# A change to a kernel

A Trainium2 kernel in raw Bass. Each change is traced through the code before it is run; then its result is given, and at the end why.

## The inputs

From the reference program:

~~~python
kernel_name = 'mk_perceiver_d1_seqx_r4_4f2611'
~~~

The reference program's inputs, by name, type and shape:

~~~text
x: float32 [32, 64, 256]
ctx_1024: float32 [32, 1601, 256]
L0_xattn_W_Q: float32 [256, 256]
L0_xattn_b_Q: float32 [256]
L0_xattn_W_K: float32 [256, 256]
L0_xattn_b_K: float32 [256]
L0_xattn_W_V: float32 [256, 256]
L0_xattn_b_V: float32 [256]
L0_xattn_W_O: float32 [256, 256]
L0_xattn_b_O: float32 [256]
L0_attn_time_decay: float32 [256]
L0_attn_time_first: float32 [256]
L0_attn_time_shift: float32 [1, 1, 256]
L0_attn_Wk: float32 [256, 256]
L0_attn_Wv: float32 [256, 256]
L0_attn_Wr: float32 [256, 256]
L0_attn_Wck: float32 [1024, 256]
L0_attn_Wcv: float32 [256, 1024]
L0_attn_Wcr: float32 [256, 256]
L0_attn_ln1_w: float32 [256]
L0_attn_ln1_b: float32 [256]
L0_attn_ln2_w: float32 [256]
L0_attn_ln2_b: float32 [256]
L0_ffn_fast_b: float32 [16, 16]
L0_ffn_w_fc: float32 [1024, 256]
L0_ffn_w_proj: float32 [256, 1024]
L0_ffn_u: float32 [1024, 16]
L0_ffn_v: float32 [16, 256]
L0_ffn_gate: float32 []
~~~

## The kernel

This version passes the check below. Parts that the changes do not touch are left out, as marked.

~~~python
from contextlib import ExitStack
import concourse.bass as bass
from concourse import mybir
F32 = mybir.dt.float32
F16 = mybir.dt.float16
ALU = mybir.AluOpType
ACT = mybir.ActivationFunctionType
AX = mybir.AxisListType
P = 128
NB, TQ, D = 32, 64, 256
NKEY = 1601
NH, DK = 16, 16
# ... lines 13 to 20 left out
TOK = NB * TQ
NTT = TOK // P
EPS = 1e-5
# ... lines 24 to 35 left out
def key_side_order():
# ... lines 37 to 41 left out
    early, after = 4, 2
# ... lines 43 to 62 left out
    kind, _, j = NUMBERED[m % len(NUMBERED)]
# ... lines 64 to 68 left out
def in_slots():
# ... lines 70 to 72 left out
    done = 0.0
# ... lines 74 to 92 left out
        def sb(name, shape, dt=F32):
            return st.enter_context(nc.sbuf_tensor(name, shape, dt))
# ... lines 95 to 111 left out
def setup_block(nc, x, wq, bq, wk, bk, wv, bv, ident_in, half_in, q_rows,
                ident, ident16, half, halfq, ones, xN, wkh, wkl, wvh, wvl, bq_c, bk_c, bv_c):
    NQ = TOK // 512
    with ExitStack() as st:
        def sb(name, shape, dt):
            return st.enter_context(nc.sbuf_tensor(name, shape, dt))
# ... lines 118 to 123 left out
        mv = sb("mv", [P, NTT, 2], F32)
        power = sb("power", [P, NTT], F32)
        veps = sb("veps", [P, NTT], F32)
        rstd = sb("rstd", [P, NTT], F32)
# ... lines 128 to 136 left out
        stat, aggr, eps_in, rstd_in, normed = sem("stat"), sem("aggr"), sem("eps_in"), sem("rstd_in"), sem("normed")
# ... lines 138 to 237 left out
def attention_block(nc, ctx_in, q_rows, ident, ident16, half, ones, wkh, wkl, wvh, wvl, bk_c, bv_c, combT):
    with ExitStack() as st:
        def sb(name, shape, dt):
            return st.enter_context(nc.sbuf_tensor(name, shape, dt))
# ... lines 242 to 282 left out
        with nc.Block() as block:
# ... lines 284 to 326 left out
            def _(pool):
                def sums(b):
                    for t in range(1, KT):
# ... lines 330 to 337 left out
                        else:
                            pool.wait_ge(acc_done, b.total(KT - 1, t - 1))
                            pool.tensor_tensor(a, a, PR[p_buf(b, t)][0:r, :], ALU.add).then_inc(acc_done, 1)
# ... lines 341 to 349 left out
            def _(act):
# ... lines 351 to 357 left out
                def key_use(q, r, n):
# ... lines 359 to 369 left out
                    if kind == "K":
# ... lines 371 to 373 left out
                        act.activation(Kh[:, o, 512 * g:512 * g + GW[g]], bank[:, 0:GW[g]], ACT.Identity,
                                       bias=bk_c[:, o:o + 1]).then_inc(k_high, 1)
                    else:
# ... lines 377 to 381 left out
                        act.copy(V[q.par][0:r, 2 * u:2 * u + nt, :],
                                 bank[0:r, 0:D * nt].rearrange("p (t d) -> p t d", t=nt)).then_inc(out_ring["V"], 1)
                def step(b, q, r):
                    for t in range(KT):
# ... lines 386 to 390 left out
                        for j in (2 * t, 2 * t + 1):
                            act.wait_ge(scored, b.total(2 * KT, j + 1))
                            act.activation(PR[p_buf(b, t)][0:m, 512 * (j % 2):512 * (j % 2) + 512], sc[j % SC][0:m, :],
                                           ACT.Exp).then_inc(exped, 1)
# ... lines 395 to 416 left out
            def _(dve):
                def split(q, g):
                    w = slice(512 * g, 512 * g + GW[g])
                    dve.wait_ge(ctx_high, q.total(NG, g + 1))
                    dve.tensor_tensor(cTl[q.par][:, :, w], ctxT[q.par][:, :, w], cTh[q.par][:, :, w],
                                      ALU.subtract).then_inc(ctx_split, 1)
                def key_use(q, r, n):
# ... lines 424 to 427 left out
                    if kind == "K":
# ... lines 429 to 434 left out
                        dve.scalar_tensor_tensor(Kl[:, o, w], bank[:, 0:GW[g]], bk_c[:, o:o + 1], Kh[:, o, w],
                                                 ALU.add, ALU.subtract).then_inc(out_ring["K"], 1)
                    elif kind == "B":
                        p, g = a
                        dve.wait_ge(in_ring["B"], q.total(COUNT["B"], j + 1))
                        dve.tensor_reduce(mx[:, p, g:g + 1], bank[:, :], AX.X, ALU.max).then_inc(out_ring["B"], 1)
                    elif kind == "R":
                        h, = a
                        dve.wait_ge(in_ring["R"], q.total(COUNT["R"], j + 1))
                        dve.tensor_reduce(mx[:, 4 * h:4 * h + 4, NG - 1],
                                          bank[:, 0:4 * KLAST].rearrange("p (a k) -> p a k", a=4),
                                          AX.X, ALU.max).then_inc(out_ring["R"], 1)
                        if h == 1:
# ... lines 448 to 451 left out
                            dve.tensor_reduce(nmx[:, :], mx[:, :, :], AX.X, ALU.max, negate=True).then_inc(maxed, 1)
                            dve.wait_ge(maxed, q.total(3, 1))
                            dve.tensor_scalar(mparts[:, :, 0], nmx[:, :], MSC, None, ALU.mult).then_inc(maxed, 1)
                            dve.wait_ge(maxed, q.total(3, 2))
                            dve.scalar_tensor_tensor(mparts[:, :, 1], nmx[:, :], MSC, mparts[:, :, 0],
                                                     ALU.mult, ALU.subtract).then_inc(maxed, 1)
# ... lines 458 to 464 left out
                def finish(b):
# ... lines 466 to 468 left out
                    dve.tensor_scalar(s_sel[:], out_ps[:, 1, :, 0:TQ], half[:, 0:1], None, ALU.mult).then_inc(outed, 1)
                    dve.tensor_scalar(o_sel[:], out_ps[:, 0, :, 0:TQ], half[:, 0:1], None, ALU.mult).then_inc(outed, 1)
                    dve.wait_ge(outed, b.total(8, 1))
                    dve.scalar_tensor_tensor(s_all[:], out_ps[:, 1, :, TQ:P], half[:, 1:2], s_sel[:],
                                             ALU.mult, ALU.add).then_inc(outed, 1)
                    dve.wait_ge(outed, b.total(8, 2))
                    dve.scalar_tensor_tensor(o_all[:], out_ps[:, 0, :, TQ:P], half[:, 1:2], o_sel[:],
                                             ALU.mult, ALU.add).then_inc(outed, 1)
                    dve.wait_ge(outed, b.total(8, 3))
                    dve.reciprocal(s_inv[:], s_all[:]).then_inc(outed, 1)
                    dve.wait_ge(outed, b.total(8, 5))
                    dve.tensor_tensor(o_nrm[:], o_all[:], s_inv[:], ALU.mult).then_inc(outed, 1)
                    dve.wait_ge(outed, b.total(8, 6))
                    for c in range(NC):
                        dve.tensor_scalar(combT[:, c, bass.ds(b.n * TQ, TQ)], o_nrm[:, c, :], bv_c[:, c:c + 1],
                                          None, ALU.add).then_inc(outed, 1)
# ... lines 485 to 511 left out
            def _(pe):
                def key_use(q, r, n):
# ... lines 514 to 535 left out
                    elif kind == "V":
                        u, = a
                        ch, cl = cTh[q.par], cTl[q.par]
                        for i in range(2):
# ... lines 540 to 544 left out
                            for c in range(NC):
                                for ct, wt in ((ch, wvh), (ch, wvl), (cl, wvh)):
                                    last = pe.matmul(bank[0:r, D * i:D * i + D], ct[:, c, w], wt[:, c, :],
                                                     start=(c == 0 and ct is ch and wt is wvh),
                                                     stop=(c == NC - 1 and ct is cl))
# ... lines 550 to 602 left out
                def step(prev, b, q, r):
                    for t in range(KT):
                        scores(b, t)
                        uses = SLOTS[t] if q is not None else []
                        first = (len(uses) + 1) // 2
                        for n in uses[:first]:
                            key_use(q, r, n)
                        if t == 0 and prev is not None:
# ... lines 611 to 613 left out
                        for n in uses[first:]:
                            key_use(q, r, n)
                    products(b, KT - 1)
                    if q is not None:
# ... lines 618 to 629 left out
                with pe.Fori(0, (NB - 4) // 2) as k:
# ... lines 631 to 636 left out
GTOK = 256
NS = 2
NGT = TOK // GTOK // NS
GTT = GTOK // P
GB = GTOK // TQ
HID = 1024
NHC = HID // P
NHP = NHC // 2
TRING = 4
TUSES = ([("O", 0), ("Z1", 0), ("X", 0), ("X", 1), ("X", 2), ("Y", 0), ("Z2", 0), ("CR", 0)]
         + [("CK", i) for i in range(NHP)] + [("CV", 0), ("Z3", 0)]
         + [("FC", i) for i in range(NHP)] + [("FP", 0)])
TKINDS = ["O", "Z1", "X", "Y", "Z2", "CR", "CK", "CV", "Z3", "FC", "FP"]
# ... lines 650 to 655 left out
def tail_block(nc, w, out, ident, xN, combT):
    with ExitStack() as st:
        def sb(name, shape, dt=F32):
            return st.enter_context(nc.sbuf_tensor(name, shape, dt))
        def both(name, shape):
            return [sb(f"{name}_{s}", shape) for s in range(NS)]
        def sem(name):
            return st.enter_context(nc.semaphore(name))
        def sems(name):
            return [sem(f"{name}_{s}") for s in range(NS)]
        wo = sb("wo", [P, NC, D])
        wkvr = sb("wkvr", [P, 3, NC, D])
        wcr = sb("wcr", [P, NC, D])
        wck = sb("wck", [P, NC, HID])
        wcv = sb("wcv", [P, NHC, D])
        wfc = sb("wfc", [P, NC, HID])
        wfp = sb("wfp", [P, NHC, D])
        bo_row = sb("bo_row", [P, D])
        cols = sb("cols", [P, 6, NC])
        low_u = sb("low_u", [16, HID])
        low_v = sb("low_v", [16, D])
        fast = sb("fast", [16, 16])
        gate = sb("gate", [16, 1])
        mix = sb("mix", [16, HID])
        ps = [st.enter_context(nc.psum_tensor(f"tps{i}", [P, 512], F32)) for i in range(NS * TRING)]
        weights_in = sem("weights_in")
        weight_block(nc, w, ident, ps, weights_in, wo, wkvr, wcr, wck, wcv, wfc, wfp, bo_row, cols,
# ... lines 683 to 692 stand in the diff
        rw = lT
        rl = [[aT[s], sT[s]] for s in range(NS)]
        cr, crs, cri = ([a[s][:, :, :] for s in range(NS)] for a in (eT, mT, pT))
        bb = both("bb", [P, NC, GTOK])
        nT = both("nT", [P, NC, GTOK])
        low = sb("low", [P, NC, GTOK])
        dd = both("dd", [P, 2, NC, GTOK])
        ee = both("ee", [P, 2, NC, GTOK])
        hid = both("hid", [P, NHC, GTOK])
# ... lines 702 to 713 stand in the diff
            return a[:, :].rearrange("p (n d) -> p n d", n=2)
        def flat(a):
# ... lines 716 to 727 stand in the diff
            def _(sp):
                def store(s, g):
                    sp.wait_ge(free[s]["FP"], g + 1)
                    sp.dma_start(out[bass.ds((NS * g + s) * GTT, GTT), :, :].rearrange("n p d -> p n d"),
                                 res[s][:]).then_inc(stored[s], 16)
                store(0, 0)
                with sp.Fori(1, NGT) as g:
                    store(1, g - 1)
                    store(0, g)
                store(1, NGT - 1)
                for s in range(NS):
                    sp.wait_ge(stored[s], 16 * NGT + 16)
            @block.gpsimd
            def _(pool):
# ... lines 742 to 784 stand in the diff
                    act.wait_ge(full[s][kind], TCOUNT[kind] * g + j + 1)
                    return bank(s, kind, j)
                def affine(s, g, kind, k):
                    b = take(s, g, kind)
                    for c in range(NC):
# ... lines 790 to 797 stand in the diff
                    act.wait_ge(wkv[s], NWKV * g + after)
                    act.activation(ee[s][:], dd[s][:], ACT.Exp).then_inc(exps[s], 1)
# ... lines 800 to 853 stand in the diff
                    dve.wait_ge(ln_stat[s], (NLN * g + k + 1) * GTT)
                    even, odd = stats[s][:, :, 1:3], stats[s][:, :, 4:6]
                    dve.tensor_tensor(m[:, 0, :], even[:, :, 0], odd[:, :, 0], ALU.add).then_inc(ln_aggr[s], 1)
                    dve.tensor_tensor(m[:, 1, :], even[:, :, 0], odd[:, :, 0], ALU.subtract).then_inc(ln_aggr[s], 1)
                    dve.tensor_tensor(m[:, 2, :], even[:, :, 1], odd[:, :, 1], ALU.add).then_inc(ln_aggr[s], 1)
                    dve.wait_ge(ln_aggr[s], (NLN * g + k) * NAG + 3)
                    dve.tensor_scalar(m[:, 3, :], m[:, 0, :], 0.5, None, ALU.mult).then_inc(ln_aggr[s], 1)
                    dve.tensor_tensor(m[:, 4, :], m[:, 1, :], m[:, 1, :], ALU.mult).then_inc(ln_aggr[s], 1)
                    dve.wait_ge(ln_aggr[s], (NLN * g + k) * NAG + 5)
# ... lines 863 to 885 stand in the diff
                def time_mix(s, g):
                    d, h = steps(dT[s]), steps(hT[s])
                    dve.wait_ge(free[s]["Z1"], NC * g + NC)
                    dve.tensor_tensor(d[:, :, 1:TQ], h[:, :, 1:TQ], h[:, :, 0:TQ - 1], ALU.subtract).then_inc(shifted[s], 1)
                    for c in range(NC):
# ... lines 891 to 904 stand in the diff
                    da, db, t = steps(dd[s][:, 0, :, :]), dd[s][:, 1, :, :], steps(top[s])
                    dve.wait_ge(free[s]["X"], 3 * g + 1)
                    dve.tensor_tensor_scan(flat(top[s]), flat(low), flat(kT[s]), 0.0, ALU.min, ALU.max).then_inc(wkv[s], 1)
                    did(s, g, 1)
                    dve.tensor_tensor(da[:, :, 1:TQ], t[:, :, 0:TQ - 1], t[:, :, 1:TQ], ALU.subtract).then_inc(wkv[s], 1)
                    dve.tensor_scalar(da[:, :, 0:1], t[:, :, 0:1], -1.0, None, ALU.mult).then_inc(wkv[s], 1)
                    dve.tensor_tensor(db, kT[s][:], top[s][:], ALU.subtract).then_inc(wkv[s], 1)
                def sum_scan(s, g):
                    ea, eb = ee[s][:, 0, :, :], ee[s][:, 1, :, :]
                    dve.wait_ge(exps[s], NEXP * g + 1)
                    dve.tensor_tensor(steps(eb)[:, :, 0:1], steps(eb)[:, :, 0:1], steps(ea)[:, :, 0:1],
                                      ALU.add).then_inc(wkv[s], 1)
                    did(s, g, 5)
                    dve.memset(steps(ea)[:, :, 0:1], 0.0).then_inc(wkv[s], 1)
                    did(s, g, 6)
                    dve.tensor_tensor_scan(flat(sT[s]), flat(ea), flat(eb), 0.0, ALU.mult, ALU.add).then_inc(wkv[s], 1)
                def log_before(s, g):
                    da, db = dd[s][:, 0, :, :], dd[s][:, 1, :, :]
                    dve.wait_ge(exps[s], NEXP * g + 2)
                    dve.tensor_tensor(steps(bb[s])[:, :, 1:TQ], steps(top[s])[:, :, 0:TQ - 1],
                                      steps(lT[s])[:, :, 0:TQ - 1], ALU.add).then_inc(wkv[s], 1)
                    did(s, g, 8)
                    dve.tensor_tensor(pT[s][:], bb[s][:], kT[s][:], ALU.max).then_inc(wkv[s], 1)
                    did(s, g, 9)
                    dve.tensor_tensor(da, bb[s][:], pT[s][:], ALU.subtract).then_inc(wkv[s], 1)
                    dve.tensor_tensor(db, kT[s][:], pT[s][:], ALU.subtract).then_inc(wkv[s], 1)
                def value_scan(s, g):
                    da, db = dd[s][:, 0, :, :], dd[s][:, 1, :, :]
                    ea, eb = ee[s][:, 0, :, :], ee[s][:, 1, :, :]
                    dve.wait_ge(exps[s], NEXP * g + 3)
                    dve.tensor_tensor(mT[s][:], eb, vT[s][:], ALU.mult).then_inc(wkv[s], 1)
                    dve.memset(steps(ea)[:, :, 0:1], 0.0).then_inc(wkv[s], 1)
                    did(s, g, 13)
                    dve.tensor_tensor_scan(flat(aT[s]), flat(ea), flat(mT[s]), 0.0, ALU.mult, ALU.add).then_inc(wkv[s], 1)
                    for c in range(NC):
                        dve.scalar_tensor_tensor(pT[s][:, c, :], kT[s][:, c, :], cols[:, 5, c:c + 1], bb[s][:, c, :],
                                                 ALU.add, ALU.max).then_inc(wkv[s], 1)
                    did(s, g, 16)
                    dve.tensor_tensor(da, bb[s][:], pT[s][:], ALU.subtract).then_inc(wkv[s], 1)
                    for c in range(NC):
                        dve.scalar_tensor_tensor(db[:, c, :], kT[s][:, c, :], cols[:, 5, c:c + 1], pT[s][:, c, :],
                                                 ALU.add, ALU.subtract).then_inc(wkv[s], 1)
                def quotient(s, g):
                    ea, eb = ee[s][:, 0, :, :], ee[s][:, 1, :, :]
                    dve.wait_ge(exps[s], NEXP * g + 4)
                    dve.tensor_tensor(steps(nT[s])[:, :, 1:TQ], steps(ea)[:, :, 1:TQ], steps(aT[s])[:, :, 0:TQ - 1],
                                      ALU.mult).then_inc(wkv[s], 1)
                    dve.tensor_tensor(mT[s][:], eb, vT[s][:], ALU.mult).then_inc(wkv[s], 1)
                    dve.tensor_tensor(sT[s][:], ea, eb, ALU.add).then_inc(wkv[s], 1)
                    did(s, g, 21)
# ... lines 955 to 1016 stand in the diff
                    before = tail_before(kind, j)
                    if before:
                        k, m = before
# ... lines 1020 to 1039 stand in the diff
                    for i in range(2):
                        for c in range(NC):
# ... lines 1042 to 1056 stand in the diff
                            last = pe.transpose(b[:, D * n + P * c:D * n + P * c + P], rw[s][:, c, P * n:P * n + P], ident[:])
                    last.then_inc(full[s]["Y"], 1)
                def channel_keys(s, g):
                    pe.wait_ge(mixed[s], 4 * g + 4)
                    by_tokens(s, g, "CR", xT[s], wcr, NC)
                    for i in range(NHP):
                        by_channels(s, g, "CK", i, wck, 2 * i, xT[s])
                def channel_values(s, g):
                    pe.wait_ge(squared[s], 2 * NHP * g + NHP)
                    by_tokens(s, g, "CV", hid[s], wcv, NHC)
                def feed_in(s, g):
# ... lines 1068 to 1100 stand in the diff
    with ExitStack() as st:
        def sem(name):
            return st.enter_context(nc.semaphore(name))
        def sb(name, shape):
            return st.enter_context(nc.sbuf_tensor(name, shape, F32))
        shapes = [(NHC, D), (NC, HID)]
        nat = [sb(f"nat{m}", [P, r, n]) for m, (r, n) in enumerate(shapes)]
        u1 = [sb(f"u1{m}", [P, r, n]) for m, (r, n) in enumerate(shapes)]
        u2 = [sb(f"u2{m}", [P, r, n]) for m, (r, n) in enumerate(shapes)]
        mean = [sb(f"mean{m}", [P, r]) for m, (r, n) in enumerate(shapes)]
        scale = [sb(f"scale{m}", [P, r]) for m, (r, n) in enumerate(shapes)]
        inv = [sb(f"inv{m}", [P, r]) for m, (r, n) in enumerate(shapes)]
        nat_in, low_in, terned, turned, kept, low_ps, low_kept, biased = (
            sem("nat_in"), sem("low_in"), sem("terned"), sem("w_turned"), sem("w_kept"), sem("low_ps"),
            sem("low_kept"), sem("biased"))
        with nc.Block() as block:
            @block.sync
            def _(sp):
                sp.dma_start(nat[0][:], w["w_fc"].rearrange("(r p) n -> p r n", p=P)).then_inc(nat_in, 16)
                sp.dma_start(nat[1][:], w["w_proj"].rearrange("(r p) n -> p r n", p=P)).then_inc(nat_in, 16)
                for dst, name in ((low_u, "u_T"), (low_v, "v"), (fast, "fast_b"), (gate, "gate"), (bo_row, "b_o")):
                    sp.dma_start(dst[:], w[name]).then_inc(low_in, 16)
                sp.dma_start(wo[:], w["w_o"].rearrange("(c p) n -> p c n", p=P)).then_inc(weights_in, 16)
                for m, name in enumerate(("wk_T", "wv_T", "wr_T")):
                    sp.dma_start(wkvr[:, m, :, :], w[name].rearrange("(c p) n -> p c n", p=P)).then_inc(weights_in, 16)
# ... lines 1126 to 1131 left out
            def _(pool):
                pool.wait_ge(low_in, 16 * 5)
                for n in range(NTT):
                    pool.tensor_tensor(xN[:, n, :], xN[:, n, :], bo_row[:], ALU.add).then_inc(biased, 1)
            @block.vector
            def _(dve):
                dve.wait_ge(nat_in, 32)
                done = 0
                for m, (r, n) in enumerate(shapes):
                    dve.tensor_reduce(mean[m][:], nat[m][:], AX.X, ALU.add, apply_absolute_value=True).then_inc(terned, 1)
                    dve.wait_ge(terned, done + 1)
                    dve.tensor_scalar(scale[m][:], mean[m][:], 1.0 / n, 1e-5, ALU.mult, ALU.max).then_inc(terned, 1)
                    dve.wait_ge(terned, done + 2)
                    dve.reciprocal(inv[m][:], scale[m][:]).then_inc(terned, 1)
                    dve.wait_ge(terned, done + 3)
                    for i in range(r):
                        dve.tensor_scalar(u1[m][:, i, :], nat[m][:, i, :], inv[m][:, i:i + 1], -1.0,
                                          ALU.mult, ALU.max).then_inc(terned, 1)
                    dve.wait_ge(terned, done + 3 + r)
                    dve.tensor_scalar(u2[m][:], u1[m][:], 1.0, MAGIC, ALU.min, ALU.add).then_inc(terned, 1)
                    dve.wait_ge(terned, done + 4 + r)
                    dve.scalar_tensor_tensor(u1[m][:], u2[m][:], MAGIC, nat[m][:], ALU.subtract,
                                             ALU.subtract).then_inc(terned, 1)
                    dve.wait_ge(terned, done + 5 + r)
                    dve.tensor_tensor(u2[m][:], u1[m][:], nat[m][:], ALU.add).then_inc(terned, 1)
                    dve.wait_ge(terned, done + 6 + r)
                    for i in range(r):
                        dve.tensor_scalar(u1[m][:, i, :], u2[m][:, i, :], scale[m][:, i:i + 1], None,
                                          ALU.mult).then_inc(terned, 1)
                    done += 6 + 2 * r
                dve.wait_ge(low_in, 16 * 5)
                for i in range(2):
                    dve.wait_ge(low_ps, i + 1)
                    dve.tensor_scalar(mix[:, 512 * i:512 * i + 512], ps[i][0:16, :], gate[:, 0:1], None,
                                      ALU.mult).then_inc(low_kept, 1)
                for b in range(4):
# ... lines 1168 to 1170 left out
                    dve.tensor_tensor(wfc[:, k, 512 * i:512 * i + 512], ps[b][:, :],
                                      wfc[:, k, 512 * i:512 * i + 512], ALU.add).then_inc(low_kept, 1)
            @block.scalar
            def _(act):
# ... lines 1175 to 1178 left out
                for b in range(4):
                    act.wait_ge(turned, 4 + b + 1)
                    act.copy(wfp[:, 2 * b:2 * b + 2, :],
                             ps[4 + b][:, :].rearrange("p (h d) -> p h d", h=2)).then_inc(kept, 1)
            @block.tensor
            def _(pe):
# ... lines 1185 to 1193 left out
                pe.wait_ge(terned, 6 + 2 * NHC)
# ... lines 1195 to 1199 left out
                pe.wait_ge(terned, 12 + 2 * NHC + 2 * NC)
                for b in range(4):
                    pe.wait_ge(kept, b + 1)
                    for h in range(2):
                        for o in range(NC):
                            last = pe.transpose(ps[4 + b][:, D * h + P * o:D * h + P * o + P],
                                                u1[1][:, o, P * (2 * b + h):P * (2 * b + h) + P], ident[:])
                    last.then_inc(turned, 1)
def kernel(**inputs):
# ... lines 1209 to 1217 left out
    first = (_np.arange(P) % 32 < DK).astype(_np.float32)
    data = {
# ... lines 1220 to 1222 left out
        "half": _np.stack([first, 1 - first], axis=1),
        "w_q": a["L0_xattn_W_Q"], "w_k": a["L0_xattn_W_K"], "w_v": a["L0_xattn_W_V"], "w_o": a["L0_xattn_W_O"],
        "b_q": columns(a["L0_xattn_b_Q"]), "b_k": columns(a["L0_xattn_b_K"]), "b_v": columns(a["L0_xattn_b_V"]),
        "b_o": _np.ascontiguousarray(_np.broadcast_to(a["L0_xattn_b_O"], (P, D))),
        "wk_T": turned("L0_attn_Wk"), "wv_T": turned("L0_attn_Wv"), "wr_T": turned("L0_attn_Wr"),
        "wcr_T": turned("L0_attn_Wcr"), "wck_T": turned("L0_attn_Wck"), "wcv_T": turned("L0_attn_Wcv"),
        "cols": _np.ascontiguousarray(_np.stack(
            [columns(a["L0_attn_" + n].reshape(D)) for n in
# ... lines 1231 to 1238 left out
    out = nc.dram_tensor("out_dram", (NTT, P, D), F32, kind="ExternalOutput").ap()
# ... lines 1240 to 1242 left out
~~~

## The check

Each version is built for the chip and then run in the instruction-level simulator with its race detector on. The run must end, and the outputs must be finite and agree with the reference within bounds. A version can fail by a data race, a semaphore race, a deadlock, NaN or inf, wrong values, a read of memory that it has not written, or a refusal by the build. The simulator fills memory that was never written with NaN and refuses most reads of bytes that still belong to an earlier tile.

## Change 1, to the kernel above

~~~diff
--- before.py
+++ after.py
@@ -683,10 +683,13 @@
                      low_u, low_v, fast, gate, mix, xN)
         x1, y, z, y2, xy, x2, res = (both(n, [P, GTT, D]) for n in ("x1", "y", "z", "y2", "xy", "x2", "res"))
         stats = both("tstats", [P, GTT, 6])
-        mv = both("tmv", [P, 6, GTT])
+        mv = both("tmv", [P, 7, GTT])
         veps = both("tveps", [P, GTT])
         rstd = both("trstd", [P, GTT])
+        rn = both("rn", [P, 4, GTT])
         power = sb("tpower", [P, GTT])
+        eps_t = sb("eps_t", [P, GTT])
+        one = sb("one", [P, 1])
         hT, dT, xT, kT, vT, eT = (both(n, [P, NC, GTOK]) for n in ("hT", "dT", "xT", "kT", "vT", "eT"))
         top, sT, lT, pT, aT, mT = (both(n, [P, NC, GTOK]) for n in ("top", "sT", "lT", "pT", "aT", "mT"))
         cb = kT
@@ -702,12 +705,12 @@
         full = [{k: sem(f"full_{k}_{s}") for k in TKINDS} for s in range(NS)]
         free = [{k: sem(f"free_{k}_{s}") for k in TKINDS} for s in range(NS)]
         preset = sem("preset")
-        cb_in = sems("cb_in")
+        cb_in, y_out, again, bb_zero = sems("cb_in"), sems("y_out"), sems("again"), sems("bb_zero")
         ln_stat, ln_aggr, ln_eps, ln_rstd, ln_out = (
             sems(n) for n in ("ln_stat", "ln_aggr", "ln_eps", "ln_rstd", "ln_out"))
         shifted, mixed, wkv, exps, squared, summed, stored, gated = (
             sems(n) for n in ("shifted", "mixed", "wkv", "exps", "squared", "xy_in", "stored", "gated"))
-        NLN, NWKV, NEXP, NAG = 4, 26, 4, 6
+        NLN, NWKV, NEXP, NAG = 3, 25, 6, 6
         def bank(s, kind, j=0):
             return ps[TRING * s + tail_bank(kind, j)]
         def in_two(a):
@@ -716,12 +719,16 @@
             return a[:, :, :].rearrange("p c k -> p (c k)")
         def steps(a):
             return a[:, :, :].rearrange("p c (b t) -> p (c b) t", t=TQ)
-        def both_streams(eng, first, second, pair):
+        def both_streams(eng, entry, first, second, pair):
+            entry(0, 0)
             first(0, 0)
-            pair(1, 0, 0, 0)
-            with eng.Fori(1, NGT) as g:
-                pair(0, g, 1, g - 1)
-                pair(1, g, 0, g)
+            entry(1, 0)
+            pair(1, 0, 0, 0, True)
+            with eng.Fori(1, NGT - 1) as g:
+                pair(0, g, 1, g - 1, True)
+                pair(1, g, 0, g, True)
+            pair(0, NGT - 1, 1, NGT - 2, True)
+            pair(1, NGT - 1, 0, NGT - 1, False)
             second(1, NGT - 1)
         with nc.Block() as block:
             @block.sync
@@ -742,43 +749,44 @@
                 def root(s, g, k):
                     pool.wait_ge(ln_eps[s], NLN * g + k + 1)
                     pool.tensor_tensor(rstd[s][:], veps[s][:], power[:], ALU.pow).then_inc(ln_rstd[s], 1)
-                def square(s, g, r, i):
-                    pool.wait_ge(free[s]["FC" if r else "CK"], NHP * g + i + 1)
-                    pool.tensor_tensor(hid[s][:, 2 * i:2 * i + 2, :], rl[s][i % 2][:], rl[s][i % 2][:],
-                                       ALU.mult).then_inc(squared[s], 1)
+                def root_again(s, g):
+                    r = rn[s]
+                    base = 4 * g
+                    pool.wait_ge(ln_rstd[s], NLN * g + 1)
+                    pool.tensor_tensor(r[:, 0, :], mv[s][:, 6, :], rstd[s][:], ALU.mult).then_inc(again[s], 1)
+                    pool.wait_ge(again[s], base + 1)
+                    pool.tensor_tensor(r[:, 1, :], r[:, 0, :], rstd[s][:], ALU.mult).then_inc(again[s], 1)
+                    pool.wait_ge(again[s], base + 2)
+                    pool.tensor_tensor(r[:, 2, :], r[:, 1, :], eps_t[:], ALU.add).then_inc(again[s], 1)
+                    pool.wait_ge(again[s], base + 3)
+                    pool.tensor_tensor(r[:, 3, :], r[:, 2, :], power[:], ALU.pow).then_inc(again[s], 1)
                 def residuals(s, g):
+                    pool.wait_ge(free[s]["Y"], g + 1)
                     pool.tensor_tensor(xy[s][:], x1[s][:], y2[s][:], ALU.add).then_inc(summed[s], 1)
+                def entry(s, g):
+                    root(s, g, 0)
+                    root_again(s, g)
                 def first(s, g):
-                    for k in range(3):
-                        root(s, g, k)
+                    root(s, g, 1)
                     residuals(s, g)
                 def second(s, g):
-                    for i in range(NHP):
-                        square(s, g, 0, i)
-                    root(s, g, 3)
-                    for i in range(NHP):
-                        square(s, g, 1, i)
-                def pair(x, gx, y, gy):
-                    square(y, gy, 0, 0)
-                    root(x, gx, 0)
-                    square(y, gy, 0, 1)
-                    root(x, gx, 1)
-                    square(y, gy, 0, 2)
-                    square(y, gy, 0, 3)
-                    root(y, gy, 3)
-                    for i in range(NHP):
-                        square(y, gy, 1, i)
-                    root(x, gx, 2)
-                    residuals(x, gx)
+                    root(s, g, 2)
+                def pair(x, gx, y, gy, more):
+                    root(y, gy, 2)
+                    if more:
+                        entry(y, gy + 1)
+                    first(x, gx)
                 for s in range(NS):
                     pool.memset(res[s][:], 0.0).then_inc(stored[s], 16)
                     pool.memset(bb[s][:], 0.0).then_inc(preset, 1)
                     pool.memset(nT[s][:], 0.0).then_inc(preset, 1)
                 pool.memset(power[:], -0.5).then_inc(preset, 1)
+                pool.memset(eps_t[:], EPS).then_inc(preset, 1)
+                pool.memset(one[:], 1.0).then_inc(preset, 1)
                 pool.memset(low[:], 3.0e38).then_inc(preset, 1)
-                pool.wait_ge(preset, 6)
+                pool.wait_ge(preset, 8)
                 pool.memset(steps(low)[:, :, 0:1], 0.0).then_inc(preset, 1)
-                both_streams(pool, first, second, pair)
+                both_streams(pool, entry, first, second, pair)
             @block.scalar
             def _(act):
                 def take(s, g, kind, j=0):
@@ -790,8 +798,9 @@
                         ins = act.activation(hT[s][:, c, :], in_two(b)[:, c, :], ACT.Identity,
                                              bias=cols[:, k + 1, c:c + 1], scale=cols[:, k, c:c + 1])
                         ins.then_inc(free[s][kind], 1)
-                def kvr(s, g):
+                def keys(s, g):
                     act.copy(kT[s][:], in_two(take(s, g, "X", 0))).then_inc(free[s]["X"], 1)
+                def values(s, g):
                     act.copy(vT[s][:], in_two(take(s, g, "X", 1))).then_inc(free[s]["X"], 1)
                     act.activation(eT[s][:], in_two(take(s, g, "X", 2)), ACT.Exp, scale=-1.0).then_inc(free[s]["X"], 1)
                 def exp_pair(s, g, after):
@@ -800,54 +809,72 @@
                 def log(s, g):
                     act.wait_ge(wkv[s], NWKV * g + 7)
                     act.activation(lT[s][:], sT[s][:], ACT.Ln).then_inc(exps[s], 1)
+                def inverse(s, g):
+                    act.wait_ge(wkv[s], NWKV * g + 24)
+                    act.activation(sT[s][:], pT[s][:], ACT.Ln).then_inc(exps[s], 1)
+                    act.wait_ge(exps[s], NEXP * g + 5)
+                    act.activation(bb[s][:], sT[s][:], ACT.Exp, scale=-1.0).then_inc(exps[s], 1)
                 def receptance(s, g):
                     act.activation(cr[s], in_two(take(s, g, "CR")), ACT.Exp, scale=-1.0).then_inc(free[s]["CR"], 1)
-                def relu(s, g, r, i):
+                    act.wait_ge(free[s]["CR"], g + 1)
+                    act.activation(crs[s], cr[s], ACT.Ln, bias=one[:, 0:1]).then_inc(gated[s], 1)
+                    act.wait_ge(gated[s], 3 * g + 1)
+                    act.activation(cri[s], crs[s], ACT.Exp, scale=-1.0).then_inc(gated[s], 1)
+                def hidden(s, g, r, i):
                     kind = "FC" if r else "CK"
                     b = take(s, g, kind, i)
-                    n = r * NHP + i
-                    if n >= 2:
-                        act.wait_ge(squared[s], 2 * NHP * g + n - 1)
+                    if r or i >= 2:
+                        act.wait_ge(squared[s], 2 * NHP * g + r * NHP + i - 1)
                     act.activation(rl[s][i % 2][:], in_two(b), ACT.Relu).then_inc(free[s][kind], 1)
+                    act.wait_ge(free[s][kind], NHP * g + i + 1)
+                    act.activation(hid[s][:, 2 * i:2 * i + 2, :], rl[s][i % 2][:], ACT.Square).then_inc(squared[s], 1)
                 def plain(s, g):
                     act.copy(hT[s][:], in_two(take(s, g, "Z3"))).then_inc(free[s]["Z3"], 1)
+                def entry(s, g):
+                    pass
                 def first(s, g):
                     affine(s, g, "Z1", 0)
-                    kvr(s, g)
+                    keys(s, g)
                     exp_pair(s, g, 4)
                     log(s, g)
                     exp_pair(s, g, 11)
+                    values(s, g)
                     exp_pair(s, g, 19)
+                    inverse(s, g)
                     affine(s, g, "Z2", 2)
                 def second(s, g):
+                    for i in range(NHP):
+                        hidden(s, g, 0, i)
                     receptance(s, g)
-                    for i in range(NHP):
-                        relu(s, g, 0, i)
                     plain(s, g)
                     for i in range(NHP):
-                        relu(s, g, 1, i)
-                def pair(x, gx, y, gy):
+                        hidden(s, g, 1, i)
+                def pair(x, gx, y, gy, more):
+                    affine(x, gx, "Z1", 0)
+                    for i in range(NHP):
+                        hidden(y, gy, 0, i)
+                    keys(x, gx)
                     receptance(y, gy)
-                    for i in range(NHP):
-                        relu(y, gy, 0, i)
-                    affine(x, gx, "Z1", 0)
-                    kvr(x, gx)
                     exp_pair(x, gx, 4)
                     log(x, gx)
+                    values(x, gx)
                     exp_pair(x, gx, 11)
                     plain(y, gy)
-                    relu(y, gy, 1, 0)
+                    hidden(y, gy, 1, 0)
                     exp_pair(x, gx, 19)
-                    for i in range(1, NHP):
-                        relu(y, gy, 1, i)
+                    hidden(y, gy, 1, 1)
+                    hidden(y, gy, 1, 2)
+                    inverse(x, gx)
+                    hidden(y, gy, 1, 3)
                     affine(x, gx, "Z2", 2)
-                both_streams(act, first, second, pair)
+                act.wait_ge(preset, 9)
+                both_streams(act, entry, first, second, pair)
             @block.vector
             def _(dve):
                 def take(s, g, kind, j=0):
                     dve.wait_ge(full[s][kind], TCOUNT[kind] * g + j + 1)
                     return bank(s, kind, j)
-                def norm(s, g, k, src, dst):
+                def deviation(s, g, k, src):
                     m = mv[s]
                     for n in range(GTT):
                         dve.bn_stats(stats[s][:, n, :], src[:, n, :]).then_inc(ln_stat[s], 1)
@@ -863,23 +890,31 @@
                     dve.scalar_tensor_tensor(m[:, 5, :], m[:, 4, :], D / 4.0, m[:, 2, :],
                                              ALU.mult, ALU.add).then_inc(ln_aggr[s], 1)
                     dve.wait_ge(ln_aggr[s], (NLN * g + k) * NAG + 6)
+                    if k == 0:
+                        dve.tensor_scalar(m[:, 6, :], m[:, 5, :], 1.0 / D, None, ALU.mult).then_inc(y_out[s], 1)
                     dve.tensor_scalar(veps[s][:], m[:, 5, :], 1.0 / D, EPS, ALU.mult, ALU.add).then_inc(ln_eps[s], 1)
+                def scaled(s, g, k, src, dst, done):
                     dve.wait_ge(ln_rstd[s], NLN * g + k + 1)
                     for n in range(GTT):
-                        dve.tensor_scalar(dst[:, n, :], src[:, n, :], m[:, 3, n:n + 1], rstd[s][:, n:n + 1],
-                                          ALU.subtract, ALU.mult).then_inc(ln_out[s], 1)
-                def normed(s, g, k):
-                    dve.wait_ge(ln_out[s], (NLN * g + k + 1) * GTT)
+                        dve.tensor_scalar(dst[:, n, :], src[:, n, :], mv[s][:, 3, n:n + 1], rstd[s][:, n:n + 1],
+                                          ALU.subtract, ALU.mult).then_inc(done, 1)
                 def fetch(s, g):
                     dve.tensor_copy(cb[s][:], combT[:, :, bass.ds((NS * g + s) * GTOK, GTOK)]).then_inc(cb_in[s], 1)
                 def enter(s, g):
                     dve.tensor_tensor(x1[s][:], in_two(take(s, g, "O")), xN[:, bass.ds((NS * g + s) * GTT, GTT), :],
                                       ALU.add).then_inc(free[s]["O"], 1)
                     dve.wait_ge(free[s]["O"], g + 1)
-                    norm(s, g, 0, x1[s], y[s])
-                    normed(s, g, 0)
-                    norm(s, g, 1, y[s], z[s])
-                def mixing(s, g, k):
+                    deviation(s, g, 0, x1[s])
+                def enter_end(s, g, after):
+                    scaled(s, g, 0, x1[s], y[s], y_out[s])
+                    dve.wait_ge(y_out[s], 3 * g + 3)
+                    if after:
+                        dve.wait_ge(full[s]["Z3"], g)
+                    dve.wait_ge(again[s], 4 * g + 4)
+                    for n in range(GTT):
+                        dve.tensor_scalar(z[s][:, n, :], y[s][:, n, :], rn[s][:, 3, n:n + 1], None,
+                                          ALU.mult).then_inc(ln_out[s], 1)
+                def mixing(s):
                     for c in range(NC):
                         dve.scalar_tensor_tensor(xT[s][:, c, :], dT[s][:, c, :], cols[:, 4, c:c + 1], hT[s][:, c, :],
                                                  ALU.mult, ALU.add).then_inc(mixed[s], 1)
@@ -891,14 +926,14 @@
                         dve.tensor_scalar(d[:, GB * c:GB * c + GB, 0:1], h[:, GB * c:GB * c + GB, 0:1],
                                           cols[:, 4, c:c + 1], None, ALU.subtract).then_inc(shifted[s], 1)
                     dve.wait_ge(shifted[s], 5 * g + 3)
-                    mixing(s, g, 0)
+                    mixing(s)
                 def channel_mix(s, g):
                     d, h = steps(dT[s]), steps(hT[s])
                     dve.wait_ge(free[s]["Z2"], NC * g + NC)
                     dve.tensor_tensor(d[:, :, 1:TQ], h[:, :, 0:TQ - 1], h[:, :, 1:TQ], ALU.subtract).then_inc(shifted[s], 1)
                     dve.tensor_tensor(d[:, :, 0:1], h[:, :, TQ - 1:TQ], h[:, :, 0:1], ALU.subtract).then_inc(shifted[s], 1)
                     dve.wait_ge(shifted[s], 5 * g + 5)
-                    mixing(s, g, 1)
+                    mixing(s)
                 def did(s, g, j):
                     dve.wait_ge(wkv[s], NWKV * g + j)
                 def running_max(s, g):
@@ -955,62 +990,72 @@
                     dve.tensor_tensor(aT[s][:], nT[s][:], mT[s][:], ALU.add).then_inc(wkv[s], 1)
                     did(s, g, 22)
                     dve.scalar_tensor_tensor(pT[s][:], eT[s][:], 1.0, sT[s][:], ALU.add, ALU.mult).then_inc(wkv[s], 1)
-                    did(s, g, 24)
-                    dve.reciprocal(sT[s][:], pT[s][:]).then_inc(wkv[s], 1)
+                def quotient_end(s, g):
+                    dve.wait_ge(exps[s], NEXP * g + 6)
+                    dve.tensor_tensor(rw[s][:], aT[s][:], bb[s][:], ALU.mult).then_inc(wkv[s], 1)
                     did(s, g, 25)
-                    dve.tensor_tensor(rw[s][:], aT[s][:], sT[s][:], ALU.mult).then_inc(wkv[s], 1)
+                    dve.memset(steps(bb[s])[:, :, 0:1], 0.0).then_inc(bb_zero[s], 1)
                 def middle(s, g):
                     dve.tensor_tensor(y2[s][:], in_two(take(s, g, "Y")), y[s][:], ALU.add).then_inc(free[s]["Y"], 1)
                     dve.wait_ge(free[s]["Y"], g + 1)
-                    norm(s, g, 2, y2[s], z[s])
-                def receptance(s, g):
-                    dve.wait_ge(free[s]["CR"], g + 1)
-                    dve.tensor_scalar(crs[s], cr[s], 1.0, None, ALU.add).then_inc(gated[s], 1)
-                    dve.wait_ge(gated[s], 3 * g + 1)
-                    dve.reciprocal(cri[s], crs[s]).then_inc(gated[s], 1)
+                    deviation(s, g, 1, y2[s])
+                def middle_end(s, g):
+                    scaled(s, g, 1, y2[s], z[s], ln_out[s])
                 def channel_out(s, g):
                     dve.wait_ge(gated[s], 3 * g + 2)
-                    dve.tensor_tensor(crs[s], in_two(take(s, g, "CV")), cri[s], ALU.mult).then_inc(free[s]["CV"], 1)
+                    dve.tensor_tensor(cr[s], in_two(take(s, g, "CV")), cri[s], ALU.mult).then_inc(free[s]["CV"], 1)
                     dve.wait_ge(free[s]["CV"], g + 1)
                     dve.wait_ge(summed[s], g + 1)
-                    dve.tensor_tensor(x2[s][:], crs[s], xy[s][:], ALU.add).then_inc(gated[s], 1)
+                    dve.tensor_tensor(x2[s][:], cr[s], xy[s][:], ALU.add).then_inc(gated[s], 1)
                     dve.wait_ge(gated[s], 3 * g + 3)
-                    norm(s, g, 3, x2[s], z[s])
+                    deviation(s, g, 2, x2[s])
+                def channel_end(s, g):
+                    scaled(s, g, 2, x2[s], z[s], ln_out[s])
                 def leave(s, g):
                     b = take(s, g, "FP")
                     dve.wait_ge(stored[s], 16 * g + 16)
                     dve.tensor_tensor(res[s][:], in_two(b), x2[s][:], ALU.add).then_inc(free[s]["FP"], 1)
-                def first(s, g):
+                def entry(s, g, after=False):
                     fetch(s, g)
                     enter(s, g)
+                    enter_end(s, g, after)
+                def first(s, g):
                     time_mix(s, g)
                     running_max(s, g)
                     sum_scan(s, g)
                     log_before(s, g)
                     value_scan(s, g)
                     quotient(s, g)
+                    quotient_end(s, g)
                     middle(s, g)
+                    middle_end(s, g)
                 def second(s, g):
                     channel_mix(s, g)
-                    receptance(s, g)
                     channel_out(s, g)
+                    channel_end(s, g)
                     leave(s, g)
-                def pair(x, gx, y, gy):
-                    fetch(x, gx)
+                def pair(x, gx, y, gy, more):
                     channel_mix(y, gy)
-                    enter(x, gx)
-                    receptance(y, gy)
                     time_mix(x, gx)
                     running_max(x, gx)
                     sum_scan(x, gx)
                     log_before(x, gx)
                     channel_out(y, gy)
+                    channel_end(y, gy)
                     value_scan(x, gx)
+                    if more:
+                        fetch(y, gy + 1)
                     quotient(x, gx)
+                    if more:
+                        enter(y, gy + 1)
+                    quotient_end(x, gx)
+                    if more:
+                        enter_end(y, gy + 1, True)
+                    middle(x, gx)
                     leave(y, gy)
-                    middle(x, gx)
-                dve.wait_ge(preset, 7)
-                both_streams(dve, first, second, pair)
+                    middle_end(x, gx)
+                dve.wait_ge(preset, 9)
+                both_streams(dve, entry, first, second, pair)
             @block.tensor
             def _(pe):
                 def give(s, g, kind, j=0):
@@ -1020,20 +1065,22 @@
                         reads = NC if k in ("Z1", "Z2") else 1
                         pe.wait_ge(free[s][k], TCOUNT[k] * reads * g + (m + 1) * reads)
                     return bank(s, kind, j)
-                def turn(s, g, kind, k):
-                    pe.wait_ge(ln_out[s], (NLN * g + k + 1) * GTT)
+                def turn(s, g, kind, norms):
+                    pe.wait_ge(ln_out[s], norms * GTT)
                     b = give(s, g, kind)
                     for c in range(NC):
                         for n in range(GTT):
                             last = pe.transpose(b[:, GTOK * c + P * n:GTOK * c + P * n + P],
                                                 z[s][:, n, P * c:P * c + P], ident[:])
                     last.then_inc(full[s][kind], 1)
-                def by_tokens(s, g, kind, src, wt, n_in):
+                def by_tokens(s, g, kind, src, wt, n_in, between=None):
                     b = give(s, g, kind)
                     for n in range(GTT):
                         for c in range(n_in):
                             last = pe.matmul(b[:, D * n:D * n + D], src[:, c, P * n:P * n + P], wt[:, c, :],
                                              start=(c == 0), stop=(c == n_in - 1))
+                        if n == 0 and between is not None:
+                            between()
                     last.then_inc(full[s][kind], 1)
                 def by_channels(s, g, kind, j, wt, o, src):
                     b = give(s, g, kind, j)
@@ -1042,15 +1089,19 @@
                             last = pe.matmul(b[:, GTOK * i:GTOK * i + GTOK], wt[:, c, P * (o + i):P * (o + i) + P],
                                              src[:, c, :], start=(c == 0), stop=(c == NC - 1))
                     last.then_inc(full[s][kind], 1)
-                def project(s, g):
+                def project(s, g, after=False):
                     pe.wait_ge(cb_in[s], g + 1)
+                    if after:
+                        pe.wait_ge(free[s]["FC"], NHP * g)
                     by_tokens(s, g, "O", cb[s], wo, NC)
-                def kvr(s, g):
+                def keys(s, g):
                     pe.wait_ge(mixed[s], 4 * g + 2)
-                    for m in range(3):
+                    by_channels(s, g, "X", 0, wkvr[:, 0, :, :], 0, xT[s])
+                def values(s, g):
+                    for m in (1, 2):
                         by_channels(s, g, "X", m, wkvr[:, m, :, :], 0, xT[s])
                 def turn_back(s, g):
-                    pe.wait_ge(wkv[s], NWKV * g + 26)
+                    pe.wait_ge(wkv[s], NWKV * g + 25)
                     b = give(s, g, "Y")
                     for n in range(GTT):
                         for c in range(NC):
@@ -1068,33 +1119,36 @@
                     pe.wait_ge(free[s]["Z3"], g + 1)
                     for i in range(NHP):
                         by_channels(s, g, "FC", i, wfc, 2 * i, hT[s])
-                def feed_out(s, g):
+                def feed_out(s, g, between=None):
                     pe.wait_ge(squared[s], 2 * NHP * g + 2 * NHP)
-                    by_tokens(s, g, "FP", hid[s], wfp, NHC)
+                    by_tokens(s, g, "FP", hid[s], wfp, NHC, between)
+                def entry(s, g):
+                    project(s, g)
                 def first(s, g):
-                    project(s, g)
-                    turn(s, g, "Z1", 1)
-                    kvr(s, g)
+                    turn(s, g, "Z1", NLN * g + 1)
+                    keys(s, g)
+                    values(s, g)
                     turn_back(s, g)
-                    turn(s, g, "Z2", 2)
+                    turn(s, g, "Z2", NLN * g + 2)
                 def second(s, g):
                     channel_keys(s, g)
                     channel_values(s, g)
-                    turn(s, g, "Z3", 3)
+                    turn(s, g, "Z3", NLN * g + 3)
                     feed_in(s, g)
                     feed_out(s, g)
-                def pair(x, gx, y, gy):
-                    project(x, gx)
+                def pair(x, gx, y, gy, more):
+                    turn(x, gx, "Z1", NLN * gx + 1)
                     channel_keys(y, gy)
-                    turn(x, gx, "Z1", 1)
-                    kvr(x, gx)
+                    keys(x, gx)
                     channel_values(y, gy)
-                    turn(y, gy, "Z3", 3)
+                    values(x, gx)
+                    turn(y, gy, "Z3", NLN * gy + 3)
                     feed_in(y, gy)
-                    feed_out(y, gy)
-                    turn_back(x, gx)
-                    turn(x, gx, "Z2", 2)
-                both_streams(pe, first, second, pair)
+                    if more:
+                        project(y, gy + 1, True)
+                    feed_out(y, gy, lambda: turn_back(x, gx))
+                    turn(x, gx, "Z2", NLN * gx + 2)
+                both_streams(pe, entry, first, second, pair)
 def weight_block(nc, w, ident, ps, weights_in, wo, wkvr, wcr, wck, wcv, wfc, wfp, bo_row, cols,
                  low_u, low_v, fast, gate, mix, xN):
     MAGIC = 1.5 * 2.0 ** 23
~~~

### Trace

1. Hunks in diff order:
 - `mv` gains row 6. `rn`, `eps_t` and `one` are new.
 - Semaphores `y_out`, `again`, `bb_zero` are new. Constants become NLN=3, NWKV=25, NEXP=6.
 - `both_streams` gains `entry` and a peeled last trip.
 - Pool loses `square`, gains `root_again`, and sets more presets.
 - ACT splits `kvr` into `keys` and `values`. It gains `inverse`, a Ln/Exp receptance, and `hidden` with Square.
 - DVE splits `norm` into `deviation` and `scaled`. Reciprocals go, and `enter_end` derives the second norm from `rn`.
 - DVE `pair` is reordered.
 - PE `turn` takes a norm count. `kvr` is split, and `by_tokens` takes `between`.

2. Presets. The increments of `preset` are bb and nT for two streams (4), power 5, eps_t 6, one 7, low 8. Pool waits 8, then the partial `low` memset gives 9. DVE and ACT wait 9. `eps_t` and `one` are written under those names before any reader, so this count agrees.

3. `both_streams`. The issue order is entry(0,0), first(0,0), entry(1,0), pair(1,0,0,0,True), the Fori from 1 to NGT-2, then two peeled pairs and second(1,NGT-1). With TOK=2048, NGT = 2048/256/2 = 4. So g runs 1 and 2, entry(0,·) is reached for 1, 2, 3 and entry(1,·) likewise. The last pair has more=False. Each stream gets four entries, which matches.

4. Norm counters. Per trip `deviation` runs three times with 6 increments of `ln_aggr` each, so NAG=6 and NLN=3 hold. `ln_out` rises 2 in `enter_end`, 2 in `middle_end`, 2 in `channel_end`: 6 = NLN*GTT. `turn` waits (3g+1)*2, (3g+2)*2, (3g+3)*2. For g=0 these are 2, 4, 6, and for g=3 they are 20, 22, 24. In stream order entry, middle, channel these are met.

5. `mv` row 6. Is it covered when Pool reads it after only `ln_rstd`? DVE writes `m[:, 6, :]` with `y_out`, then `veps` with `ln_eps`. Pool's `root` waits `ln_eps`, and `root_again` follows through `ln_rstd`. The Trainium skill's PSUM page calls the VectorE queue strict FIFO, and the counted waits of this code (for example `outed` at 1 with two writes in flight) also rest on ordered completion. `y_out` is 1+2=3 per trip, awaited at 3g+3. `again` is 4 per trip, with waits base+1 to base+3 and 4g+4. All agree.

6. `wkv` by hand:
 - `running_max` gives 1 to 4.
 - `sum_scan` gives 5 to 7.
 - `log_before` gives 8 to 11.
 - `value_scan` gives mT 12, memset 13, scan 14, pT 15 and 16, da 17, db 18 and 19.
 - `quotient` gives nT 20, mT 21, sT 22, aT 23, pT 24.
 - `quotient_end` gives 25.

 The waits 4, 7, 11, 19, 24 and PE's 25 name the right writers.

7. `exps` by hand. In `first` on ACT: exp_pair(4) makes 1, log 2, exp_pair(11) 3, exp_pair(19) 4, inverse 5 and 6. DVE waits 1, 2, 3, 4 and 6, so the counts agree with NEXP=6. What the counts cover is a separate matter, taken up next.

8. Split of `kvr`. Who orders the reads of `kT`, `vT` and `eT` on DVE?
 - `running_max` waits `free[s]["X"]` at 3g+1. `keys` is the first X increment, so `kT` is covered.
 - `eT` is read in `quotient`, after `exps` at 6g+4. In `first`, exp_pair(19) follows `values` on ACT, so that read is covered.
 - `vT` is first read in `value_scan`: `dve.wait_ge(exps[s], NEXP * g + 3)` and then `dve.tensor_tensor(mT[s][:], eb, vT[s][:], ALU.mult)`. Its writer is `act.copy(vT[s][:], ...)` in `values`, which increments `free[s]["X"]`.

9. Does `exps` at 3 imply that the copy is done? In ACT's `pair` the order is log, `values(x, gx)`, `exp_pair(x, gx, 11)`, so the copy stands ahead of the third increment and the read is covered. In ACT's `first` the order is `log(s, g)`, `exp_pair(s, g, 11)`, `values(s, g)`, `exp_pair(s, g, 19)`. There the copy comes after the third increment.

10. Run it for s=0, g=0. DVE's `log_before` takes `wkv[0]` to 11. ACT's exp_pair(11) runs and `exps[0]` becomes 3. ACT next takes `full["X"]` at 2 and starts the copy into `vT[0]`. At the same time DVE passes `exps >= 3` and issues the multiply on `vT[0]`. Between `log_before` and this read DVE waits on `wkv` at 8 and 9 and on `exps` at 2 and 3, and on nothing for X beyond 1. The hunks leave `value_scan` untouched, and its lines are printed whole. Engines run in parallel and meet only at semaphores, as the Trainium skill's architecture page states. So a write and a read of `vT[0]` stand unordered on every schedule. The bytes also hold no earlier value in this block, so an early read would see unwritten fill.

11. Could PE close it? PE's `values` needs no DVE step between, and nothing from it returns to DVE before the multiply. The previous `first` ran all of `kvr` before any exponent, so `exps` at 3 had covered it. The question ends in an unordered pair.

12. Remaining places.
 - `bb` is overwritten by `inverse` after `wkv` 24, its column restored after 25. The reads in `value_scan` are complete by then.
 - `hidden` waits `squared` two back before reusing `rl`, and its own Relu through `free`, as needed.
 - Receptance reuses `cr` in `channel_out` after `gated` 2, when its Ln reader has finished.
 - For a circle in `pair`: `project(y, gy+1, True)` needs FC 3's Relu, which follows `inverse(x)`. That needs `quotient(x)`, which DVE issues before `enter`. No cycle appears there.
 - `tail_bank` and `tail_before` are left out, so bank reuse cannot be traced fully.

13. Weighing. One fault is certain on any schedule: the first call of `first` reads `vT[0]` with no wait on its copy. The race detector should name it before values matter. A report of unwritten bytes or NaN from the same read is the lesser possibility. The forecast is a data race.

Verdict before the run: it fails with a data race (chance of passing: 4 in 100).

### Result

The version failed with a data race.

~~~text
RaceCondition: Single-core race (core 0)
READ(vT_0) without proper synchronization with prior op WRITE(vT_0) which is Activation instruction #1471, but this READ is only synchronized with Activation instructions through #1470.
Prior Instruction I-6649 : ACT TensorCopy wait:S[full_X_0]>=2 out=[dt.float32@vT_0_set:[[512, 128], [1, 512]]] in=[dt.float32@tps3_set:[[512, 128], [1, 512]]]  update:S[free_X_0]++1
Current Instruction I-7199 : DVE TensorTensor wait:S[exps_0]>=3 out=[dt.float32@mT_0_set:[[512, 128], [1, 512]]] in=[dt.float32@ee_0_set+512:[[1024, 128], [1, 512]], dt.float32@vT_0_set:[[512, 128], [1, 512]]] op=AluOpType.mult  update:S[wkv_0]++1
~~~

## Trying a fix

Steps 8 to 10 found this fault. The message's write, I-6649, is the copy into vT_0 in `values`, Activation #1471; its read, I-7199, waits `exps_0` at 3 and is ordered only through #1470. The repair puts `values` before `exp_pair(s, g, 11)` in ACT's `first`, as `pair` already does.

~~~diff
--- before.py
+++ after.py
@@ -838,6 +838,6 @@
                     exp_pair(s, g, 4)
                     log(s, g)
+                    values(s, g)
                     exp_pair(s, g, 11)
-                    values(s, g)
                     exp_pair(s, g, 19)
                     inverse(s, g)
~~~

With the swap the third increment of `exps[0]` comes after both copies of `values`, so the multiply in `value_scan` is covered for `vT` as in `pair`. No count changes. PE issues its `values` right after `keys` in `first`, without a DVE step between, so no circle should arise. The race stopped the run early, so a second fault may be hidden, mainly in the bank order of the left-out `tail_bank` and `tail_before`; the printed waits look complete. Chance of passing: 85 in 100.

The patched version deadlocked.

~~~text
DeadlockException: Deadlock detected!
simulate(): machine quiescent with 56 timeline(s) still parked — deadlock:
  core 0 I-6443: parked on SemWait { wait: SyncWait { sync_type: semaphore, id: 188, ant_name: Some("free_FP_0"), wait_mode: sem_ge_imm, wait_value: Some(1), wait_reg: None }, receive_overhead_ns: 0 }
  core 0 I-6520: parked on SemWait { wait: SyncWait { sync_type: semaphore, id: 213, ant_name: Some("ln_eps_0"), wait_mode: sem_ge_imm, wait_value: Some(3), wait_reg: None }, receive_overhead_ns: 35 }
  core 0 I-6522: parked on DeviceAcquire { device: Engine { engine: Pool, component: WAIT_STAGE }, role: OTHER, parts: DeviceParts { mask: 65535, mode: 0 } }
  core 0 I-6524: parked on DeviceAcquire { device: Engine { engine: Pool, component: WAIT_STAGE }, role: OTHER, parts: DeviceParts { mask: 65535, mode: 0 } }
[cut]
~~~

### A second try, on top of the first

The race is gone, and a deadlock that it hid now shows. Pool waits `ln_eps_0` at 3, the third `deviation` of stream 0, called in `channel_out`; `free_FP_0` at 1 is the store behind it. The message is cut before the cause. `channel_out` needs `gated` at 2, thus `receptance`. The change put that after all four `hidden(y, gy, 0, i)`, the last of which waits for CK 3. `TUSES` puts CR at index 7 and CK 3 at 11; with `TRING = 4` they likely share a bank, as X 1 at index 3 in tps3 suggests. Then PE's `give` for CK 3 waits for `free` of CR, which only `receptance` raises: a circle. A repair must free CR before CK 3 is awaited, so `receptance` goes ahead of the loop, in `pair` and in `second` alike.

~~~diff
--- before.py
+++ after.py
@@ -844,7 +844,7 @@
                     affine(s, g, "Z2", 2)
                 def second(s, g):
+                    receptance(s, g)
                     for i in range(NHP):
                         hidden(s, g, 0, i)
-                    receptance(s, g)
                     plain(s, g)
                     for i in range(NHP):
@@ -852,8 +852,8 @@
                 def pair(x, gx, y, gy, more):
                     affine(x, gx, "Z1", 0)
+                    receptance(y, gy)
                     for i in range(NHP):
                         hidden(y, gy, 0, i)
                     keys(x, gx)
-                    receptance(y, gy)
                     exp_pair(x, gx, 4)
                     log(x, gx)
~~~

PE issues CR before the CK uses, so `receptance` can run first and release the bank. It writes `eT`, `mT` and `pT` of its stream, while `hidden` uses `aT`, `sT` and `hid`, so nothing new overlaps, and no count changes. Under a ring of four the later uses, `project` before `feed_out` included, show no further circle. The left-out bank functions and the trips beyond the deadlock remain the risk. Chance of passing: 86 in 100.

The patched version passed the check.

The passing run confirms both reorderings together, though not on a chip. The patch cures the race and the circle. It gives up running `exp_pair(s, g, 11)` ahead of `values` in `first`, and the four CK `hidden` calls, with `keys` in `pair`, ahead of `receptance`. No run tested the two places of `receptance` apart. The shared bank of CR and CK 3 is a guess at left-out lines. The first forecast says "both copies of `values`"; one is an `ACT.Exp` activation. The printed code shows no further place to mend.

## Why change 1 failed

A wait covers only what was done before the increment it awaits. That comes from the code and the message. Before the change `kvr` finished all three X reads ahead of `exp_pair(s, g, 4)`, so every later exponent count covered `vT`. The Trainium skill's architecture overview says that the engines run in parallel and that unsynchronised access is a real hazard, so a chip could read `vT_0` early; not run.

The runs showed a second fault, a deadlock. Its rule is that uses which share a bank must be released by the reading engine in an order that never puts a release behind a use waiting for it. Before the change ACT called `receptance` ahead of the CK reads, the order in which PE issues them. The deadlock and the pass after `receptance` moved fit this rule; the bank assignment itself is likely, since `tail_bank` and `tail_before` are left out.

The trace in hindsight. The forecast was right. Step 9 decided it by comparing the two ACT orders, and step 10 traced it to the very pair of the message. Recounted: NGT 4, preset 9, `wkv` 25, `exps` 6 and `y_out` 3 per trip, and `ln_aggr` 6 per norm, all agree. Step 10's unwritten fill is a guess, since earlier blocks may have used those bytes; no run shows it. Step 12 left bank reuse to `tail_bank` and `tail_before`, which are not printed, and its search for a circle followed `project`, not the new place of `receptance`. There lay the second fault, which the race hid and the run after the first try showed as a deadlock. The passing run of the patched version reported no fault in the counters, the new presets, `rn`, `bb` or the order of `project`.

To carry over. When a group of writes is split and part of it moved later on its engine, recheck every reader whose cover was a later semaphore count of that engine, in the prologue path as well as in the loop body. When a read that frees a bank is moved later, recheck also that no use ahead of it waits for that bank.
